# A change to a kernel

A Trainium2 kernel in raw Bass. Each change is traced through the code before it is run; then its result is given, and at the end why.

## The inputs

The reference program's inputs, by name, type and shape:

~~~text
x: float32 [16, 56, 128]
ctx_1024: float32 [16, 1500, 128]
mask_BxSxS2_if1: int32 [16, 56, 1500]
g_xattn: float32 [1]
g_ffn: float32 [1]
L0_xattn_qw: float32 [128, 128]
L0_xattn_qb: float32 [128]
L0_xattn_kw: float32 [128, 128]
L0_xattn_kb: float32 [128]
L0_xattn_vw: float32 [128, 128]
L0_xattn_vb: float32 [128]
L0_xattn_ow: float32 [128, 128]
L0_xattn_ob: float32 [128]
L0_ffn_gate_w: float32 [128, 8]
L0_ffn_bias: float32 [8]
L0_ffn_up_w: float32 [8, 128, 512]
L0_ffn_up_b: float32 [8, 512]
L0_ffn_down_w: float32 [8, 512, 128]
L0_ffn_down_b: float32 [8, 128]
L0_ffn_sw_up: float32 [128, 512]
L0_ffn_sb_up: float32 [512]
L0_ffn_sw_down: float32 [512, 128]
L0_ffn_sb_down: float32 [128]
~~~

## The kernel

This version passes the check below. Parts that the changes do not touch are left out, as marked.

~~~python
from contextlib import ExitStack
import numpy as np
import concourse.bass as bass
from concourse import mybir
ALU = mybir.AluOpType
ACT = mybir.ActivationFunctionType
F32 = mybir.dt.float32
F16 = mybir.dt.float16
I32 = mybir.dt.int32
AX = mybir.AxisListType
P = 128
B, S, D, H = 16, 56, 128, 16
DH = D // H
NK = 1500
KT = 12
KLAST = NK - (KT - 1) * P
PAIRS = H // 2
QW = 2 * S
HQ = H * S
RT = HQ // P
TOK = B * S
TT = TOK // P
MROW = 64
ONEROW = 96
QSPLIT = ONEROW - MROW
NR = S + 1
ROWS = MROW + NR
NCH = 3
CH = 512
VW = 2 * DH + 1
V_SCALE = 16.0
P_SCALE = 256.0
WIN = 4
H0 = [min(P * t // S, H - WIN) for t in range(RT)]
BIG = 32768.0
E = 8
NE = E + 1
HID = 4 * D
HC = HID // P
EPS = 1e-5
HALF = TOK // 2
def constants():
# ... lines 43 to 48 left out
    onehot = np.tile(skip.astype(np.float16) * np.float16(BIG), (1, 2 * PAIRS))
    rank = np.tile(np.arange(E, 0, -1, dtype=np.float32), (P, TT))
# ... lines 51 to 58 left out
def flamingo_kernel(nc, d, out):
    with ExitStack() as ctx:
        def sb(name, shape, dt=F32):
            return ctx.enter_context(nc.sbuf_tensor(name, shape, dt))
        def sem(name):
            return ctx.enter_context(nc.semaphore(name))
# ... lines 65 to 68 left out
        onehot = sb("onehot", [P, PAIRS * QW], F16)
        rank = sb("rank", [P, TT * E])
        w_raw = sb("w_raw", [P, 4, D])
        w_t = sb("w_t", [P, 4, D])
        q_bias = sb("q_bias", [P, D])
        k_bias = sb("k_bias", [P, 1])
        v_bias = sb("v_bias", [P, 1])
        gates = sb("gates", [P, 2])
        tanh_g = sb("tanh_g", [P, 2])
        xq = sb("xq", [P, B, D])
        stat = sb("stat", [P, B, 6])
        mv = sb("mv", [P, B, 2])
        rstd = sb("rstd", [P, B])
        lnT = sb("lnT", [P, B * NR])
        q_all = sb("q_all", [P, B, D])
        q_any = sb("q_any", [P, PAIRS, 2, 4, 2 * DH])
        q_hi = sb("q_hi", [64, 2, 4 * QW], F16)
        mask_raw = sb("mask_raw", [P, 2, NK], I32)
        mask_abs = sb("mask_abs", [P, 1])
        any_key = sb("any_key", [P, 1])
        fill = sb("fill", [P, 1])
        mask_add = sb("mask_add", [P, NK], F16)
        ctx_raw = sb("ctx_raw", [P, 2, KT, D])
        ctxT = sb("ctxT", [P, NK])
        k_hi = sb("k_hi", [P, NK], F16)
        k_lo = sb("k_lo", [P, NK], F16)
        keys = sb("keys", [P, 2, PAIRS, NK], F16)
        qrs = sb("qrs", [P, 2, PAIRS, 2, S], F16)
        ones_row = sb("ones_row", [1, NK], F16)
        q_stage = sb("q_stage", [P, PAIRS, 2, S], F16)
        v_ext = sb("v_ext", [P, 2, KT, H, VW], F16)
        pv_sum = sb("pv_sum", [P, RT * WIN, DH])
        p_hi = sb("p_hi", [P, 3, HQ], F16)
        p_lo = sb("p_lo", [P, 3, HQ], F16)
        p_scale = sb("p_scale", [P, 1])
        lo_row = sb("lo_row", [64, 1])
        max_part = sb("max_part", [QW, PAIRS, NCH])
        neg_max = sb("neg_max", [QW, PAIRS])
        probs = sb("probs", [P, 3, HQ])
# ... lines 108 to 136 left out
        k_dram = nc.dram_tensor("k_dram", (2, P, NK), F16, kind="Internal").ap()
        ring = ctx.enter_context(nc.psum_tensor("ring", [P, 3, 512], F32))
        st = ctx.enter_context(nc.psum_tensor("st", [P, 2, 2, 512], F32))
        pv = ctx.enter_context(nc.psum_tensor("pv", [P, 512], F32))
# ... lines 141 to 143 left out
        w_turned w_copied stats_done rstd_var rstd_done ln_done ln_turned ln_copied q_made q_stored
        ctx_turned ctx_copied k_made k_hi_stored k_lo_stored v_made v_stored
        mask_abs_done any_done mask_ready onehot_placed q_blanked q_spread q_hi_done q_built blocks_zeroed v_hi_stored p_hi_done p_lo_done sums_read ones_placed
        q_moved scored max_read max_merged max_turned max_copied
        st_made exps_done pv_done recip_done normed_done blocks_done attn_made attn_stored dve_step
# ... lines 149 to 152 left out
        s = {n: sem("s_" + n) for n in names}
        ctx_loaded = [sem(f"s_ctx_loaded{u}") for u in range(2)]
        mask_loaded = [sem(f"s_mask_loaded{u}") for u in range(2)]
        up_loaded = [sem(f"s_up_loaded{u}") for u in range(2)]
        down_loaded = [sem(f"s_down_loaded{u}") for u in range(2)]
        def turn(k, u):
            return k - u + 2
        keys_placed = [sem(f"s_keys_placed{c}") for c in range(NCH)]
        block = ctx.enter_context(nc.Block())
        mr = slice(MROW, ROWS)
        QA, QB = slice(MROW, ONEROW), slice(ONEROW + 1, ROWS)
        def known(k, below):
            return isinstance(k, int) and k < below
        def tile_keys(j):
            return P if j < KT - 1 else KLAST
        def chunk(c):
            return slice(c * CH, min((c + 1) * CH, NK))
        STEPS, done = [], 0
        for others, count in (("V0", 2), ("V1 T0", 1), ("V2 T1", 1), ("K0 T2", 2), ("K1", 2), ("K2", 2),
                              ("A0", 3), ("Q0 Q1", 2), ("", 3), ("", 3), ("", 3), ("M0 M1 -", 0)):
            scores = [("S", done + i) for i in range(count)]
            others = [None if x == "-" else (x[0], int(x[1])) for x in others.split()]
            STEPS.append(scores[:1] + others + scores[1:])
            done += count
        Q_STEP = STEPS.index(next(step for step in STEPS if ("Q", 0) in step))
        ORDER = [slot for step in STEPS for slot in step]
        assert done == PAIRS * NCH and len(ORDER) % 3 == 0
        RING = {slot: i % 3 for i, slot in enumerate(ORDER) if slot}
        KIND = {"V": (1, NCH, "v_stored"), "T": (2, NCH, "ctx_copied"), "K": (2, NCH, "k_lo_stored"),
                "Q": (2, 2, "q_built"), "A": (-1, 1, "attn_stored"), "S": (1, PAIRS * NCH, "max_read"),
                "M": (1, 2, "max_copied")}
        def present(slot, k):
            off = KIND[slot[0]][0]
            return not isinstance(k, int) or 0 <= k + off < B
        def ring_free(pe, k, slot):
            i = ORDER.index(slot)
            while True:
                i -= 3
                if i < 0:
                    i, k = i + len(ORDER), k - 1
                if known(k, -2):
                    return
                if ORDER[i] and present(ORDER[i], k):
                    off, count, name = KIND[ORDER[i][0]]
                    pe.wait_ge(s[name], count * (k + off) + ORDER[i][1] + 1)
                    return
        def sp_load_batch(sp, n):
            k, u = n
            src = d["ctx"][bass.ds(k, 1), :, :]
            sp.dma_start(ctx_raw[:, u, 0:KT - 1, :],
                         src[:, 0:(KT - 1) * P, :].rearrange("b (t p) d -> p (b t) d", p=P)).then_inc(ctx_loaded[u], 16)
            sp.dma_start(ctx_raw[0:KLAST, u, KT - 1, :],
                         src[:, (KT - 1) * P:NK, :].rearrange("b p d -> p (b d)")).then_inc(ctx_loaded[u], 16)
            msk = d["mask"][bass.ds(k, 1), :, :].rearrange("b q k -> q (b k)")
            sp.dma_start(mask_raw[QA, u, :], msk[0:QSPLIT, :]).then_inc(mask_loaded[u], 16)
            sp.dma_start(mask_raw[QB, u, :], msk[QSPLIT:S, :]).then_inc(mask_loaded[u], 16)
        def sp_place(sp, n, c):
            k, u = n
            if not known(k, 2):
                sp.wait_ge(s["st_made"], KT * (k - 2) + 4 * (c + 1))
            for rows in (QA, QB):
                nq = rows.stop - rows.start
                sp.dma_start(keys[rows, u, :, chunk(c)],
                             mask_add[rows, chunk(c)].unsqueeze(1).to_broadcast([nq, PAIRS, chunk(c).stop - c * CH]))\
                    .then_inc(keys_placed[c], 16)
            if c == 0:
                sp.wait_ge(s["k_spilled"], 32 * (k + 1))
            for r in range(4):
                sp.dma_start(keys[16 * r:16 * r + 16, u, :, chunk(c)],
                             k_dram[r % 2, :, chunk(c)].rearrange("(p i) k -> i p k", i=16))\
                    .then_inc(keys_placed[c], 16)
        def sp_unit(sp, b):
            k, u = b
            n = (k + 2, u)
            if not known(k, -2) and not (isinstance(k, int) and k + 2 >= B):
                sp.wait_ge(s["k_lo_stored"], NCH * (k + 3))
                sp.dma_start(k_dram[0], k_hi[:, :]).then_inc(s["k_spilled"], 16)
                sp.dma_start(k_dram[1], k_lo[:, :]).then_inc(s["k_spilled"], 16)
                if not (isinstance(k, int) and (k + 3 >= B or k + 3 < 2)):
                    sp_load_batch(sp, (k + 3, 1 - u))
                for c in range(NCH):
                    sp_place(sp, n, c)
        def pe_ctx_turn(pe, b, c):
            k, u = b
            ring_free(pe, k, ("T", c))
            if c == 0:
                pe.wait_ge(ctx_loaded[u], 16 * turn(k + 2, u))
            for i in range(4):
                j = 4 * c + i
                m = tile_keys(j)
                mm = nc.tensor.transpose(ring[:, RING[("T", c)], i * P:i * P + m],
                                         ctx_raw[0:m, u, j, :], ident[0:m, 0:m])
            mm.then_inc(s["ctx_turned"], 1)
        def pe_k(pe, b, c):
            k, u = b
            ring_free(pe, k, ("K", c))
            pe.wait_ge(s["ctx_copied"], NCH * (k + 2) + c + 1)
            w = chunk(c).stop - c * CH
            nc.tensor.matmul(ring[:, RING[("K", c)], 0:w], w_t[:, 1, :], ctxT[:, chunk(c)],
                             start=True, stop=True).then_inc(s["k_made"], 1)
        def pe_v(pe, b, c):
            k, u = b
            ring_free(pe, k, ("V", c))
            for i in range(4):
                j = 4 * c + i
                m = tile_keys(j)
                mm = nc.tensor.matmul(ring[0:m, RING[("V", c)], i * P:(i + 1) * P], ctxT[:, j * P:j * P + m],
                                      w_t[:, 2, :], start=True, stop=True)
            mm.then_inc(s["v_made"], 1)
        def pe_q_waits(pe, b):
            for g in range(2):
                ring_free(pe, b[0], ("Q", g))
            pe.wait_ge(s["q_blanked"], 2 * (b[0] + 3))
        def pe_q(pe, b, g):
            bank = ring[0:64, RING[("Q", g)], 0:4 * QW].rearrange("r (p h q) -> r p h q", p=4, h=2)
            for i in range(4):
                for h in range(2):
                    mm = nc.tensor.matmul(bank[:, i, h, :], q_any[mr, 4 * g + i, h, :, :].rearrange("q r d -> q (r d)"),
                                          skip[mr, :], start=True, stop=True)
            mm.then_inc(s["q_spread"], 1)
        def pe_score(pe, b, m):
            k, u = b
            c, p = divmod(m, PAIRS)
            w = chunk(c).stop - c * CH
            ring_free(pe, k, ("S", m))
            if m == 0:
                pe.wait_ge(s["q_moved"], k + 2)
            if p == 0:
                pe.wait_ge(keys_placed[c], 96 * (k + 2))
            nc.tensor.matmul(ring[0:QW, RING[("S", m)], 0:w],
                             qrs[0:ROWS, 1 - u, p, :, :].rearrange("r h q -> r (h q)"),
                             keys[0:ROWS, 1 - u, p, chunk(c)], start=True, stop=True).then_inc(s["scored"], 1)
        def pe_max_row(pe, b, g):
            k, u = b
            ring_free(pe, k, ("M", g))
            if g == 0:
                pe.wait_ge(s["max_merged"], k + 2)
            for i in range(4):
                mm = nc.tensor.matmul(ring[ONEROW:ONEROW + 1, RING[("M", g)], i * QW:(i + 1) * QW],
                                      neg_max[:, 4 * g + i:4 * g + i + 1], ident[0:QW, 0:QW], start=True, stop=True)
            mm.then_inc(s["max_turned"], 1)
        def pe_scores_t(pe, b, j):
            k, u = b
            m = tile_keys(j)
            if j == 0:
                pe.wait_ge(s["max_copied"], 2 * (k + 1))
            if j >= 2 or not known(k, 1):
                pe.wait_ge(s["p_hi_done"], KT * k + j - 1)
            for p in range(PAIRS):
                mm = nc.tensor.matmul(st[0:m, j % 2, p // 4, QW * (p % 4):QW * (p % 4 + 1)],
                                      keys[0:ROWS, u, p, j * P:j * P + m],
                                      qrs[0:ROWS, u, p, :, :].rearrange("r h q -> r (h q)"),
                                      start=True, stop=True)
            mm.then_inc(s["st_made"], 1)
        def pe_pv(pe, b, j):
            k, u = b
            m = tile_keys(j)
            pe.wait_ge(s["p_lo_done"], KT * k + j + 1)
            if j == 0:
                pe.wait_ge(s["v_stored"], NCH * (k + 1))
                if not known(k, 1):
                    pe.wait_ge(s["sums_read"], k)
            for t in range(RT):
                for part in (p_hi, p_lo):
                    mm = nc.tensor.matmul(pv_win[:, t, :, :].rearrange("p h w -> p (h w)"),
                                          part[0:m, j % 3, t * P:(t + 1) * P],
                                          v_ext[0:m, u, j, H0[t]:H0[t] + WIN, :].rearrange("p h w -> p (h w)"),
                                          start=(j == 0 and t == 0 and part is p_hi),
                                          stop=(j == KT - 1 and part is p_lo), skip_group_check=True)
            mm.then_inc(s["pv_done"], 1)
        def pe_attn(pe, b):
            k, u = b
            if known(-k if isinstance(k, int) else k, -B + 1):
                pe.wait_ge(s["attn_stored"], B - 1)
            else:
                ring_free(pe, k, ("A", 0))
            pe.wait_ge(s["blocks_done"], k)
            for t in range(RT):
                mm = nc.tensor.matmul(ring[:, RING[("A", 0)], 0:S], blocks[:, t, :], pick[:, t, :],
                                      start=(t == 0), stop=(t == RT - 1))
            mm.then_inc(s["attn_made"], 1)
        PE_SLOT = {"T": pe_ctx_turn, "K": pe_k, "V": pe_v, "S": pe_score, "M": pe_max_row,
                   "Q": pe_q, "A": lambda pe, b, c: pe_attn(pe, b)}
        def attends(k):
            return not isinstance(k, int) or k >= 0
        LAG = 2
        def pe_unit(pe, b):
            k, u = b
            for j in range(KT):
                if attends(k):
                    pe_scores_t(pe, b, j)
                if j == Q_STEP and present(("Q", 0), k):
                    pe_q_waits(pe, b)
                for slot in STEPS[j]:
                    if slot and slot[0] != "M" and present(slot, k):
                        PE_SLOT[slot[0]](pe, b, slot[1])
                if j >= LAG and attends(k):
                    pe_pv(pe, b, j - LAG)
                if j < LAG and attends(k - 1) and not known(k, 1):
                    pe_pv(pe, (k - 1, 1 - u), KT - LAG + j)
            for g in range(2):
                if present(("M", g), k):
                    pe_max_row(pe, b, g)
        def act_ctx(act, b, c):
            k, u = b
            act.wait_ge(s["ctx_turned"], NCH * (k + 2) + c + 1)
            if not known(k, -1):
                act.wait_ge(s["v_made"], NCH * (k + 1) + c + 1)
            w = chunk(c).stop - c * CH
            nc.scalar.activation(ctxT[:, chunk(c)], ring[:, RING[("T", c)], 0:w],
                                 ACT.Copy).then_inc(s["ctx_copied"], 1)
        def act_k_hi(act, b, c):
            k, u = b
            act.wait_ge(s["k_made"], NCH * (k + 2) + c + 1)
            if c == 0 and not known(k, -1):
                for x in keys_placed:
                    act.wait_ge(x, 96 * (k + 2))
            w = chunk(c).stop - c * CH
            nc.scalar.activation(k_hi[:, chunk(c)], ring[:, RING[("K", c)], 0:w], ACT.Identity,
                                 bias=k_bias[:, 0:1]).then_inc(s["k_hi_stored"], 1)
        def v_parts(b, c):
            v = 1 - b[1]
            src = ring[:, RING[("V", c)], :].rearrange("p (n w) -> p n w", w=DH)
            full = 4 if c < NCH - 1 else 3
            dst = v_ext[:, v, 4 * c:4 * c + full, :, :].rearrange("p i h w -> p (i h) w")
            out_ = [(src[:, 0:full * H, :], dst)]
            if c == NCH - 1:
                out_.append((src[0:KLAST, 3 * H:4 * H, :], v_ext[0:KLAST, v, KT - 1, :, :]))
            return out_
        def act_v(act, b, c):
            k, u = b
            act.wait_ge(s["v_made"], NCH * (k + 1) + c + 1)
            if not known(k, 1):
                act.wait_ge(s["pv_done"], KT * (k - 1) + 4 * (c + 1))
            for src, dst in v_parts(b, c):
                op = nc.scalar.activation(dst[:, :, 0:DH], src, ACT.Copy, scale=V_SCALE)
            op.then_inc(s["v_hi_stored"], 1)
        def act_query(act, b):
            k, u = b
            act.wait_ge(s["any_done"], 2 * (k + 3))
            if not known(k, -1):
                act.wait_ge(s["q_spread"], 2 * (k + 2))
            for h in range(2):
                nc.scalar.activation(q_any[mr, :, h, :, h * DH:(h + 1) * DH],
                                     q_all[mr, bass.ds(k + 2, 1), :].rearrange("q b (p d) -> q (b p) d", p=PAIRS)
                                     [:, :, h * DH:(h + 1) * DH].unsqueeze(2).to_broadcast([NR, PAIRS, 4, DH]),
                                     ACT.Copy, scale=any_key[mr, 0:1]).then_inc(s["q_blanked"], 1)
        def act_q_hi(act, b, g):
            k, u = b
            act.wait_ge(s["q_spread"], 2 * (k + 2) + g + 1)
            if not known(k, -1):
                act.wait_ge(s["q_built"], 2 * (k + 1) + g + 1)
            nc.scalar.activation(q_hi[:, g, :], ring[0:64, RING[("Q", g)], 0:4 * QW], ACT.Copy,
                                 scale=lo_row[:, 0:1]).then_inc(s["q_hi_done"], 1)
        def act_attn(act, b):
            k, u = b
            act.wait_ge(s["attn_made"], k)
            nc.scalar.activation(attnT[:, bass.ds((k - 1) * S, S)], ring[:, RING[("A", 0)], 0:S], ACT.Identity,
                                 bias=v_bias[:, 0:1]).then_inc(s["attn_stored"], 1)
        def act_max_row(act, b, g):
            k, u = b
            act.wait_ge(s["max_turned"], 2 * (k + 1) + g + 1)
            nc.scalar.activation(qrs[ONEROW:ONEROW + 1, 1 - u, 4 * g:4 * g + 4, :, :].rearrange("r p h q -> r (p h q)"),
                                 ring[ONEROW:ONEROW + 1, RING[("M", g)], 0:4 * QW],
                                 ACT.Copy).then_inc(s["max_copied"], 1)
        def act_exp(act, b, j):
            k, u = b
            m = tile_keys(j)
            act.wait_ge(s["st_made"], KT * k + j + 1)
            if j >= 3 or not known(k, 1):
                act.wait_ge(s["pv_done"], KT * k + j - 2)
            nc.scalar.activation(probs[0:m, j % 3, :].rearrange("p (h c) -> p h c", h=2),
                                 st[0:m, j % 2, :, 0:HQ // 2], ACT.Exp, bias=p_scale[0:m, 0:1])\
                .then_inc(s["exps_done"], 1)
        def act_exp_hi(act, b, j):
            m = tile_keys(j)
            nc.scalar.activation(p_hi[0:m, j % 3, :].rearrange("p (h c) -> p h c", h=2),
                                 st[0:m, j % 2, :, 0:HQ // 2], ACT.Exp, bias=p_scale[0:m, 0:1])\
                .then_inc(s["p_hi_done"], 1)
        ACT_SLOT = {"T": act_ctx, "K": act_k_hi, "V": act_v,
                    "Q": act_q_hi, "A": lambda act, b, c: act_attn(act, b)}
        def act_unit(act, b):
            k, u = b
            for j in range(KT):
                if j == Q_STEP - 1 and present(("Q", 0), k):
                    act_query(act, b)
                if attends(k):
                    act_exp(act, b, j)
                for slot in STEPS[j]:
                    if slot and slot[0] in ACT_SLOT and present(slot, k):
                        ACT_SLOT[slot[0]](act, b, slot[1])
                if attends(k):
                    act_exp_hi(act, b, j)
            for g in range(2):
                if present(("M", g), k):
                    act_max_row(act, b, g)
        def dve_mask(dve, b):
            k, u = b
            dve.wait_ge(mask_loaded[u], 16 * turn(k + 2, u))
            nc.vector.tensor_reduce(mask_abs[mr, :], mask_raw[mr, u, :], AX.X, ALU.max,
                                    apply_absolute_value=True).then_inc(s["mask_abs_done"], 1)
            dve.wait_ge(s["mask_abs_done"], k + 3)
            if not known(k, -1):
                dve.wait_ge(s["q_blanked"], 2 * (k + 2))
                dve.wait_ge(s["onehot_placed"], k + 2)
            nc.vector.tensor_scalar(any_key[mr, :], mask_abs[mr, :], 0.0, None,
                                    ALU.is_gt).then_inc(s["any_done"], 1)
            dve.wait_ge(s["any_done"], 2 * (k + 2) + 1)
            nc.vector.tensor_scalar(fill[mr, :], any_key[mr, :], -BIG, None, ALU.mult).then_inc(s["any_done"], 1)
            dve.wait_ge(s["any_done"], 2 * (k + 2) + 2)
            if not known(k, -1):
                for x in keys_placed:
                    dve.wait_ge(x, 96 * (k + 2))
            nc.vector.tensor_scalar(mask_add[mr, :], mask_raw[mr, u, :], 0.0, fill[mr, 0:1],
                                    ALU.is_equal, ALU.mult).then_inc(s["mask_ready"], 1)
        def dve_k_lo(dve, b, c):
            k, u = b
            dve.wait_ge(s["k_hi_stored"], NCH * (k + 2) + c + 1)
            w = chunk(c).stop - c * CH
            nc.vector.scalar_tensor_tensor(out=k_lo[:, chunk(c)], in0=ring[:, RING[("K", c)], 0:w],
                                           scalar=k_bias[:, 0:1], in1=k_hi[:, chunk(c)],
                                           op0=ALU.add, op1=ALU.subtract).then_inc(s["k_lo_stored"], 1)
        def dve_v_lo(dve, b, c):
            k, u = b
            dve.wait_ge(s["v_hi_stored"], NCH * (k + 1) + c + 1)
            for src, dst in v_parts(b, c):
                op = nc.vector.scalar_tensor_tensor(out=dst[:, :, DH:2 * DH], in0=src, scalar=V_SCALE,
                                                    in1=dst[:, :, 0:DH], op0=ALU.mult, op1=ALU.subtract)
            op.then_inc(s["v_stored"], 1)
        def dve_q(dve, b, g):
            k, u = b
            dve.wait_ge(s["q_hi_done"], 2 * (k + 2) + g + 1)
            if g == 0 and not known(k, -1):
                dve.wait_ge(s["q_moved"], k + 2)
            nc.vector.tensor_tensor(q_stage[0:64, 4 * g:4 * g + 4, :, :].rearrange("r p h q -> r (p h q)"),
                                    ring[0:64, RING[("Q", g)], 0:4 * QW], q_hi[:, g, :],
                                    ALU.subtract).then_inc(s["q_built"], 1)
        def dve_move_q(dve, b):
            k, u = b
            dve.wait_ge(s["q_built"], 2 * (k + 2))
            dve.wait_ge(s["onehot_placed"], k + 2)
            if not known(k, 1):
                dve.wait_ge(s["st_made"], KT * k)
            nc.vector.tensor_copy(qrs[0:ROWS, 1 - u, :, :, :].rearrange("r p h q -> r (p h q)"),
                                  q_stage[0:ROWS, :, :, :].rearrange("r p h q -> r (p h q)"))\
                .then_inc(s["q_moved"], 1)
        def dve_max(dve, b, m):
            k, u = b
            c, p = divmod(m, PAIRS)
            w = chunk(c).stop - c * CH
            dve.wait_ge(s["scored"], PAIRS * NCH * (k + 1) + m + 1)
            nc.vector.tensor_reduce(max_part[:, p, c:c + 1], ring[0:QW, RING[("S", m)], 0:w], AX.X,
                                    ALU.max).then_inc(s["max_read"], 1)
        def dve_merge_max(dve, b):
            k, u = b
            dve.wait_ge(s["max_read"], PAIRS * NCH * (k + 2))
            if not known(k, 0):
                dve.wait_ge(s["max_turned"], 2 * (k + 1))
            nc.vector.tensor_reduce(neg_max[:, :], max_part[:, :, :], AX.X, ALU.max,
                                    negate=True).then_inc(s["max_merged"], 1)
        def dve_norm(dve, b):
            k, u = b
            dve.wait_ge(s["pv_done"], KT * k)
            nc.vector.reciprocal(recip[:, :], pv_win[:, :, WIN - 1, VW - 1:VW]).then_inc(s["recip_done"], 1)
            nc.vector.tensor_reduce(pv_sum[:, :, :].rearrange("p n w -> p (n w)"),
                                    pv_win[:, :, :, 0:2 * DH].rearrange("p t h (v w) -> p (t h) w v", v=2),
                                    AX.X, ALU.add).then_inc(s["sums_read"], 1)
            dve.wait_ge(s["recip_done"], k)
            dve.wait_ge(s["sums_read"], k)
            if not known(k, 2):
                dve.wait_ge(s["blocks_done"], k - 1)
            nc.vector.tensor_tensor(normed[:, :, :].rearrange("p t (h w) -> p t h w", h=WIN),
                                    pv_sum[:, :, :].rearrange("p (t h) w -> p t h w", t=RT),
                                    recip[:, :].unsqueeze(2).unsqueeze(3).to_broadcast([P, RT, WIN, DH]),
                                    ALU.mult).then_inc(s["normed_done"], 1)
        DVE_SLOT = {"K": dve_k_lo, "S": dve_max, "V": dve_v_lo, "Q": dve_q}
        def dve_unit(dve, b):
            k, u = b
            if present(("V", 0), k):
                dve_move_q(dve, b)
            for j in range(KT):
                if j == 2 and present(("A", 0), k):
                    dve_norm(dve, b)
                if j == 3 and present(("K", 0), k):
                    dve_mask(dve, b)
                for slot in STEPS[j]:
                    if slot and slot[0] in DVE_SLOT and present(slot, k):
                        DVE_SLOT[slot[0]](dve, b, slot[1])
            if present(("S", 0), k):
                dve_merge_max(dve, b)
        def pool_blocks(pool, b):
            k, u = b
            pool.wait_ge(s["normed_done"], k)
            if not known(k, 2):
                pool.wait_ge(s["attn_made"], k - 1)
            for t in range(RT):
                op = nc.gpsimd.tensor_tensor(blocks[:, t, DH * H0[t]:DH * (H0[t] + WIN)], normed[:, t, :],
                                             own[:, t, :], ALU.mult)
            op.then_inc(s["blocks_done"], 1)
        def pool_onehot(pool, b):
            k, u = b
            pool.wait_ge(s["any_done"], 2 * (k + 3))
            if not known(k, -1):
                pool.wait_ge(s["q_moved"], k + 2)
            if attends(k):
                pool.wait_ge(s["p_lo_done"], KT * k + Q_STEP)
            nc.gpsimd.tensor_tensor(q_stage[mr, :, :, :].rearrange("r p h q -> r (p h q)"), onehot[mr, :],
                                    any_key[mr, 0:1].to_broadcast([NR, PAIRS * QW]),
                                    ALU.mult).then_inc(s["onehot_placed"], 1)
        def pool_p_lo(pool, b, j):
            k, u = b
            m = tile_keys(j)
            if j == Q_STEP and present(("Q", 0), k):
                pool.wait_ge(s["onehot_placed"], k + 3)
            pool.wait_ge(s["p_hi_done"], KT * k + j + 1)
            nc.gpsimd.tensor_tensor(p_lo[0:m, j % 3, :], probs[0:m, j % 3, :], p_hi[0:m, j % 3, :],
                                    ALU.subtract).then_inc(s["p_lo_done"], 1)
        def pool_unit(pool, b):
            k, u = b
            for j in range(KT):
                if j == Q_STEP and present(("Q", 0), k):
                    pool_onehot(pool, b)
                if attends(k):
                    pool_p_lo(pool, b, j)
                if j == 3 and present(("A", 0), k):
                    pool_blocks(pool, b)
        def units(eng, unit):
            for k in (-2, -1, 0):
                unit(eng, (k, k % 2))
            with eng.Fori(1, B - 4, 2) as i:
                for v in range(2):
                    unit(eng, (eng.snap(i + v), 1 - v))
            for k in (B - 3, B - 2, B - 1):
                unit(eng, (k, k % 2))
        down_banks = [[ring[:, 0, :], ring[:, 1, :]], [ring[:, 2, :], pv[:, :]]]
        TILES = [range(0, 4), range(4, TT)]
        def sp_expert(sp, e, v):
            if e >= 2:
                sp.wait_ge(s["up_made"], HC * (e - 1))
            sp.dma_start(up_w[:, v, :], d["up_w"][bass.ds(e, 1), :, :].rearrange("e k i -> k (e i)"))\
                .then_inc(up_loaded[v], 16)
            if e >= 2:
                sp.wait_ge(s["down_made"], 2 * (e - 1))
            sp.dma_start(down_w[:, v, :, :],
                         d["down_w"][bass.ds(e, 1), :, :].rearrange("e (c i) h -> i (e c) h", c=HC))\
                .then_inc(down_loaded[v], 16)
        def pe_up(pe, e, v):
            pe.wait_ge(up_loaded[v], 8 * turn(e, v))
            for c in range(HC):
                if not isinstance(e, int) or 4 * e + c >= 2:
                    pe.wait_ge(s["hidden_done"], HC * e + c - 1)
                for h in range(2):
                    mm = nc.tensor.matmul(st[:, c % 2, h, 0:HALF], up_w[:, v, c * P:(c + 1) * P],
                                          xnT[:, h * HALF:(h + 1) * HALF], start=True, stop=True)
                mm.then_inc(s["up_made"], 1)
        def act_gelu(act, e, v):
            for c in range(HC):
                act.wait_ge(s["up_made"], HC * e + c + 1)
                if c == 0 and (not isinstance(e, int) or e >= 2):
                    act.wait_ge(s["down_made"], 2 * (e - 1))
                nc.scalar.activation(hidden[:, v, c, :].rearrange("p (h t) -> p h t", h=2),
                                     st[:, c % 2, :, 0:HALF], ACT.Gelu,
                                     bias=up_bias[:, bass.ds(e * HC + c, 1)]).then_inc(s["hidden_done"], 1)
        def pe_down(pe, e, v):
            pe.wait_ge(down_loaded[v], 8 * turn(e, v))
            pe.wait_ge(s["hidden_done"], HC * (e + 1))
            for h in range(2):
                if not isinstance(e, int) or e >= 2:
                    pe.wait_ge(s["mixed"], 2 * (e - 2) + h + 1)
                for i, t in enumerate(TILES[h]):
                    for c in range(HC):
                        mm = nc.tensor.matmul(down_banks[v][h][:, i * P:(i + 1) * P],
                                              hidden[:, v, c, t * P:(t + 1) * P], down_w[:, v, c, :],
                                              start=(c == 0), stop=(c == HC - 1))
                mm.then_inc(s["down_made"], 1)
        def dve_mix(dve, e, v):
            for h in range(2):
                dve.wait_ge(s["down_made"], 2 * e + h + 1)
                if not isinstance(e, int) or e >= 1:
                    dve.wait_ge(s["mixed"], 2 * (e - 1) + h + 1)
                for i, t in enumerate(TILES[h]):
                    op = nc.vector.scalar_tensor_tensor(out=acc[:, t, :], in0=down_banks[v][h][:, i * P:(i + 1) * P],
                                                        scalar=route[:, bass.ds(e, 1), t:t + 1]
                                                        .rearrange("p e t -> p (e t)"),
                                                        in1=acc[:, t, :], op0=ALU.mult, op1=ALU.add)
                op.then_inc(s["mixed"], 1)
        @block.sync
        def _(sp):
# ... lines 641 to 645 left out
            sp_load_batch(sp, (0, 0))
            sp.dma_start(q_bias[mr, :], d["qb"].unsqueeze(0).to_broadcast([NR, D])).then_inc(s["consts_loaded"], 16)
            sp.dma_start(k_bias[:, :], d["kb"].unsqueeze(1)).then_inc(s["consts_loaded"], 16)
            sp.dma_start(v_bias[:, :], d["vb"].unsqueeze(1)).then_inc(s["consts_loaded"], 16)
            sp.dma_start(onehot[mr, :], d["c_onehot"]).then_inc(s["consts_loaded"], 16)
            sp.dma_start(skip[mr, :], d["c_skip"]).then_inc(s["weights_loaded"], 16)
            sp.dma_start(pick[:, :, :], d["c_pick"]).then_inc(s["consts_loaded"], 16)
            sp.dma_start(own[:, :, :], d["c_own"]).then_inc(s["consts_loaded"], 16)
            sp_load_batch(sp, (1, 1))
            sp.wait_ge(s["ones_set"], 4)
            sp.dma_start(keys[ONEROW:ONEROW + 1, :, :, :].rearrange("r u p k -> r (u p) k"),
                         ones_row[:, :].unsqueeze(1).to_broadcast([1, 2 * PAIRS, NK])).then_inc(s["ones_placed"], 16)
            sp.dma_start(x_tok[:, :, :], d["x"].rearrange("b q d -> (b q) d").rearrange("(t p) d -> p t d", p=P))\
                .then_inc(s["ffn_consts"], 16)
# ... lines 660 to 678 left out
        NFFN = 9
        NCONST = 6
        @block.scalar
        def _(act):
# ... lines 683 to 685 left out
            act.wait_ge(s["stats_done"], 2 * B + 1)
            nc.scalar.activation(rstd[mr, :], rstd[mr, :], ACT.Sqrt).then_inc(s["rstd_var"], 1)
            act.wait_ge(s["ln_turned"], 1)
            nc.scalar.activation(lnT[:, 0:8 * NR], ring[:, 1, 0:8 * NR], ACT.Copy).then_inc(s["ln_copied"], 1)
            act.wait_ge(s["ln_turned"], 2)
            nc.scalar.activation(lnT[:, 8 * NR:16 * NR], ring[:, 2, 0:8 * NR], ACT.Copy).then_inc(s["ln_copied"], 1)
            act.wait_ge(s["consts_loaded"], 16 * NCONST)
            act.wait_ge(s["ones_set"], 4)
# ... lines 694 to 705 left out
            act.wait_ge(s["bias_turned"], 1)
            nc.scalar.activation(up_bias[:, :], ring[:, 0, 0:NE * HC], ACT.Copy).then_inc(s["bias_copied"], 1)
            act.wait_ge(s["score_raw"], 1)
            nc.scalar.activation(score[:, :, :], score[:, :, :], ACT.Sigmoid).then_inc(s["score_done"], 1)
# ... lines 710 to 794 left out
        def _(dve):
# ... lines 796 to 804 left out
            for b in range(B):
                nc.vector.bn_stats(stat[mr, b, :], xq[mr, b, :]).then_inc(s["stats_done"], 1)
            for b in range(B):
                dve.wait_ge(s["stats_done"], B if b == 0 else B + b)
                nc.vector.bn_aggr(mv[mr, b, :], stat[mr, b, :]).then_inc(s["stats_done"], 1)
            dve.wait_ge(s["stats_done"], 2 * B)
            nc.vector.tensor_scalar(rstd[mr, :], mv[mr, :, 1:2].rearrange("p b o -> p (b o)"), EPS, None,
                                    ALU.add).then_inc(s["stats_done"], 1)
            dve.wait_ge(s["rstd_var"], 1)
            nc.vector.reciprocal(rstd[mr, :], rstd[mr, :]).then_inc(s["rstd_done"], 1)
            dve.wait_ge(s["rstd_done"], 1)
            for b in range(B):
# ... lines 817 to 831 left out
            for h in range(2):
                t0, t1 = TILES[h][0], TILES[h][-1] + 1
                dve.wait_ge(s["projected"], h + 1)
                nc.vector.tensor_tensor(xn[:, t0:t1, :],
                                        down_banks[0][h][:, 0:(t1 - t0) * P].rearrange("p (t d) -> p t d", d=D),
                                        o_bias[:, :].unsqueeze(1).to_broadcast([P, t1 - t0, D]),
                                        ALU.add).then_inc(s["x1_step"], 1)
            for h in range(2):
                t0, t1 = TILES[h][0], TILES[h][-1] + 1
                dve.wait_ge(s["x1_step"], h + 1)
                nc.vector.scalar_tensor_tensor(out=x_tok[:, t0:t1, :], in0=xn[:, t0:t1, :], scalar=tanh_g[:, 0:1],
                                               in1=x_tok[:, t0:t1, :], op0=ALU.mult,
                                               op1=ALU.add).then_inc(s["x1_done"], 1)
            for t in range(TT):
                if t in (0, 4):
# ... lines 847 to 852 left out
            nc.vector.tensor_scalar(ln_rstd[:, :], ln_mv[:, :, 1:2].rearrange("p t o -> p (t o)"), EPS, None,
                                    ALU.add).then_inc(s["ffn_var"], 1)
            dve.wait_ge(s["ffn_ln_done"], 1)
            nc.vector.reciprocal(ln_rstd[:, :], ln_rstd[:, :]).then_inc(s["ffn_var"], 1)
# ... lines 857 to 861 left out
            nc.vector.tensor_tensor(score[:, :, :], ring[:, 1, 0:TT * E].rearrange("p (t e) -> p t e", e=E),
                                    gate_b[:, :].unsqueeze(1).to_broadcast([P, TT, E]),
                                    ALU.add).then_inc(s["score_raw"], 1)
            dve.wait_ge(s["score_done"], 1)
            steps = [0]
            def then(op):
                op.then_inc(s["route_step"], 1)
                steps[0] += 1
                dve.wait_ge(s["route_step"], steps[0])
            def over_experts(v):
                return v.unsqueeze(2).to_broadcast([P, TT, E])
# ... lines 873 to 889 left out
            nc.vector.tensor_tensor(route[:, 0:E, :].rearrange("p e t -> p t e"), pick1[:, :, :], pick2[:, :, :],
                                    ALU.add).then_inc(s["route_done"], 1)
            for h in range(2):
                t0, t1 = TILES[h][0], TILES[h][-1] + 1
# ... lines 894 to 905 left out
            nc.vector.tensor_reduce(tmpv[:, :], acc[:, :, :], AX.X, ALU.max,
                                    apply_absolute_value=True).then_inc(s["out_step"], 1)
            dve.wait_ge(s["out_step"], 1)
            nc.vector.tensor_scalar(tmpv[:, :], tmpv[:, :], 0.1, 1e-6, ALU.mult, ALU.add).then_inc(s["out_step"], 1)
            dve.wait_ge(s["out_step"], 2)
            nc.vector.reciprocal(tmpv[:, :], tmpv[:, :]).then_inc(s["out_step"], 1)
# ... lines 912 to 921 left out
        def _(pool):
            nc.gpsimd.memset(mask_raw[ONEROW:ONEROW + 1, :, :], 1).then_inc(s["blocks_zeroed"], 1)
            pool.wait_ge(s["blocks_zeroed"], 1)
            nc.gpsimd.memset(q_any[mr, :, :, :, :], 0.0).then_inc(s["blocks_zeroed"], 1)
            pool.wait_ge(s["blocks_zeroed"], 2)
            nc.gpsimd.memset(blocks[:, :, :], 0.0).then_inc(s["blocks_zeroed"], 1)
            pool.wait_ge(s["blocks_zeroed"], 3)
            pool.wait_ge(s["consts_loaded"], 16 * NCONST)
            pool.wait_ge(s["q_stored"], 1)
            units(pool, pool_unit)
            pool_blocks(pool, (B, 0))
_INS = {
# ... lines 934 to 938 left out
def kernel(**inputs):
# ... lines 940 to 949 left out
    for k, a in arrays.items():
        feeds["in_" + k] = a
        aps[k] = nc.dram_tensor("in_" + k, a.shape, mybir.dt.from_np(a.dtype), kind="ExternalInput").ap()
    out = nc.dram_tensor("out_0", (B, S, D), F32, kind="ExternalOutput").ap()
# ... lines 954 to 957 left out
~~~

## The check

Each version is built for the chip and then run in the instruction-level simulator with its race detector on. The run must end, and the outputs must be finite and agree with the reference within bounds. A version can fail by a data race, a semaphore race, a deadlock, NaN or inf, wrong values, a read of memory that it has not written, or a refusal by the build. The simulator fills memory that was never written with NaN and refuses most reads of bytes that still belong to an earlier tile. The race detector takes semaphore waits and drains, with what follows from them, as order. Queue order serves between TensorE's matmuls and transposes, except in the row-tile case below; on another engine it does not order a compute instruction's write after an earlier compute instruction's read, whatever the distance. It also counts as data races, when nothing orders them, two engines on one PSUM bank and 32-partition quadrant, reads included; two matmuls from different row tiles of one tiling mode into one bank and quadrant; and two Pool instructions in which different Q7 cores both read or both write the same 16 partitions, the cores being counted from each operand's start partition. A wait on an engine's compute instruction covers its earlier compute instructions. Most reads of SBUF or PSUM bytes last written under another tensor's name are refused, padding included.

## Change 1, to the kernel above

~~~diff
--- before.py
+++ after.py
@@ -84,7 +84,7 @@
         q_any = sb("q_any", [P, PAIRS, 2, 4, 2 * DH])
         q_hi = sb("q_hi", [64, 2, 4 * QW], F16)
         mask_raw = sb("mask_raw", [P, 2, NK], I32)
-        mask_abs = sb("mask_abs", [P, 1])
+        mask_abs = sb("mask_abs", [P, 2])
         any_key = sb("any_key", [P, 1])
         fill = sb("fill", [P, 1])
         mask_add = sb("mask_add", [P, NK], F16)
@@ -168,8 +168,8 @@
         def chunk(c):
             return slice(c * CH, min((c + 1) * CH, NK))
         STEPS, done = [], 0
-        for others, count in (("V0", 2), ("V1 T0", 1), ("V2 T1", 1), ("K0 T2", 2), ("K1", 2), ("K2", 2),
-                              ("A0", 3), ("Q0 Q1", 2), ("", 3), ("", 3), ("", 3), ("M0 M1 -", 0)):
+        for others, count in (("V0", 2), ("V1 T0", 1), ("V2 T1", 1), ("T2 K0", 2), ("K1", 3), ("K2", 3),
+                              ("A0", 3), ("Q0", 2), ("Q1", 3), ("", 3), ("", 1), ("M0 M1 -", 0)):
             scores = [("S", done + i) for i in range(count)]
             others = [None if x == "-" else (x[0], int(x[1])) for x in others.split()]
             STEPS.append(scores[:1] + others + scores[1:])
@@ -259,9 +259,8 @@
                 mm = nc.tensor.matmul(ring[0:m, RING[("V", c)], i * P:(i + 1) * P], ctxT[:, j * P:j * P + m],
                                       w_t[:, 2, :], start=True, stop=True)
             mm.then_inc(s["v_made"], 1)
-        def pe_q_waits(pe, b):
-            for g in range(2):
-                ring_free(pe, b[0], ("Q", g))
+        def pe_q_waits(pe, b, g):
+            ring_free(pe, b[0], ("Q", g))
             pe.wait_ge(s["q_blanked"], 2 * (b[0] + 3))
         def pe_q(pe, b, g):
             bank = ring[0:64, RING[("Q", g)], 0:4 * QW].rearrange("r (p h q) -> r p h q", p=4, h=2)
@@ -341,18 +340,16 @@
             for j in range(KT):
                 if attends(k):
                     pe_scores_t(pe, b, j)
-                if j == Q_STEP and present(("Q", 0), k):
-                    pe_q_waits(pe, b)
+                for g in range(2):
+                    if ("Q", g) in STEPS[j] and present(("Q", g), k):
+                        pe_q_waits(pe, b, g)
                 for slot in STEPS[j]:
-                    if slot and slot[0] != "M" and present(slot, k):
+                    if slot and present(slot, k):
                         PE_SLOT[slot[0]](pe, b, slot[1])
                 if j >= LAG and attends(k):
                     pe_pv(pe, b, j - LAG)
                 if j < LAG and attends(k - 1) and not known(k, 1):
                     pe_pv(pe, (k - 1, 1 - u), KT - LAG + j)
-            for g in range(2):
-                if present(("M", g), k):
-                    pe_max_row(pe, b, g)
         def act_ctx(act, b, c):
             k, u = b
             act.wait_ge(s["ctx_turned"], NCH * (k + 2) + c + 1)
@@ -361,15 +358,6 @@
             w = chunk(c).stop - c * CH
             nc.scalar.activation(ctxT[:, chunk(c)], ring[:, RING[("T", c)], 0:w],
                                  ACT.Copy).then_inc(s["ctx_copied"], 1)
-        def act_k_hi(act, b, c):
-            k, u = b
-            act.wait_ge(s["k_made"], NCH * (k + 2) + c + 1)
-            if c == 0 and not known(k, -1):
-                for x in keys_placed:
-                    act.wait_ge(x, 96 * (k + 2))
-            w = chunk(c).stop - c * CH
-            nc.scalar.activation(k_hi[:, chunk(c)], ring[:, RING[("K", c)], 0:w], ACT.Identity,
-                                 bias=k_bias[:, 0:1]).then_inc(s["k_hi_stored"], 1)
         def v_parts(b, c):
             v = 1 - b[1]
             src = ring[:, RING[("V", c)], :].rearrange("p (n w) -> p n w", w=DH)
@@ -429,46 +417,54 @@
             nc.scalar.activation(p_hi[0:m, j % 3, :].rearrange("p (h c) -> p h c", h=2),
                                  st[0:m, j % 2, :, 0:HQ // 2], ACT.Exp, bias=p_scale[0:m, 0:1])\
                 .then_inc(s["p_hi_done"], 1)
-        ACT_SLOT = {"T": act_ctx, "K": act_k_hi, "V": act_v,
+        ACT_SLOT = {"T": act_ctx, "V": act_v, "M": act_max_row,
                     "Q": act_q_hi, "A": lambda act, b, c: act_attn(act, b)}
         def act_unit(act, b):
             k, u = b
             for j in range(KT):
-                if j == Q_STEP - 1 and present(("Q", 0), k):
-                    act_query(act, b)
                 if attends(k):
                     act_exp(act, b, j)
+                if j == Q_STEP - 2 and present(("Q", 0), k):
+                    act_query(act, b)
                 for slot in STEPS[j]:
                     if slot and slot[0] in ACT_SLOT and present(slot, k):
                         ACT_SLOT[slot[0]](act, b, slot[1])
                 if attends(k):
                     act_exp_hi(act, b, j)
-            for g in range(2):
-                if present(("M", g), k):
-                    act_max_row(act, b, g)
-        def dve_mask(dve, b):
-            k, u = b
-            dve.wait_ge(mask_loaded[u], 16 * turn(k + 2, u))
-            nc.vector.tensor_reduce(mask_abs[mr, :], mask_raw[mr, u, :], AX.X, ALU.max,
-                                    apply_absolute_value=True).then_inc(s["mask_abs_done"], 1)
-            dve.wait_ge(s["mask_abs_done"], k + 3)
+        def dve_mask_max(dve, b, h):
+            k, u = b
+            if h == 0:
+                dve.wait_ge(mask_loaded[u], 16 * turn(k + 2, u))
+            nc.vector.tensor_reduce(mask_abs[mr, h:h + 1], mask_raw[mr, u, h * NK // 2:(h + 1) * NK // 2], AX.X,
+                                    ALU.max, apply_absolute_value=True).then_inc(s["mask_abs_done"], 1)
+        def dve_any(dve, b):
+            k, u = b
+            dve.wait_ge(s["mask_abs_done"], 2 * (k + 3))
             if not known(k, -1):
                 dve.wait_ge(s["q_blanked"], 2 * (k + 2))
                 dve.wait_ge(s["onehot_placed"], k + 2)
-            nc.vector.tensor_scalar(any_key[mr, :], mask_abs[mr, :], 0.0, None,
-                                    ALU.is_gt).then_inc(s["any_done"], 1)
+            nc.vector.tensor_scalar(any_key[mr, :], mask_abs[mr, 0:1], mask_abs[mr, 1:2], 0.0,
+                                    ALU.max, ALU.is_gt).then_inc(s["any_done"], 1)
             dve.wait_ge(s["any_done"], 2 * (k + 2) + 1)
             nc.vector.tensor_scalar(fill[mr, :], any_key[mr, :], -BIG, None, ALU.mult).then_inc(s["any_done"], 1)
+        def dve_mask(dve, b):
+            k, u = b
             dve.wait_ge(s["any_done"], 2 * (k + 2) + 2)
             if not known(k, -1):
                 for x in keys_placed:
                     dve.wait_ge(x, 96 * (k + 2))
             nc.vector.tensor_scalar(mask_add[mr, :], mask_raw[mr, u, :], 0.0, fill[mr, 0:1],
                                     ALU.is_equal, ALU.mult).then_inc(s["mask_ready"], 1)
-        def dve_k_lo(dve, b, c):
-            k, u = b
+        def dve_k(dve, b, c):
+            k, u = b
+            dve.wait_ge(s["k_made"], NCH * (k + 2) + c + 1)
+            if c == 0 and not known(k, -1):
+                for x in keys_placed:
+                    dve.wait_ge(x, 96 * (k + 2))
+            w = chunk(c).stop - c * CH
+            nc.vector.tensor_scalar(k_hi[:, chunk(c)], ring[:, RING[("K", c)], 0:w], k_bias[:, 0:1], None,
+                                    ALU.add).then_inc(s["k_hi_stored"], 1)
             dve.wait_ge(s["k_hi_stored"], NCH * (k + 2) + c + 1)
-            w = chunk(c).stop - c * CH
             nc.vector.scalar_tensor_tensor(out=k_lo[:, chunk(c)], in0=ring[:, RING[("K", c)], 0:w],
                                            scalar=k_bias[:, 0:1], in1=k_hi[:, chunk(c)],
                                            op0=ALU.add, op1=ALU.subtract).then_inc(s["k_lo_stored"], 1)
@@ -525,7 +521,7 @@
                                     pv_sum[:, :, :].rearrange("p (t h) w -> p t h w", t=RT),
                                     recip[:, :].unsqueeze(2).unsqueeze(3).to_broadcast([P, RT, WIN, DH]),
                                     ALU.mult).then_inc(s["normed_done"], 1)
-        DVE_SLOT = {"K": dve_k_lo, "S": dve_max, "V": dve_v_lo, "Q": dve_q}
+        DVE_SLOT = {"K": dve_k, "S": dve_max, "V": dve_v_lo, "Q": dve_q}
         def dve_unit(dve, b):
             k, u = b
             if present(("V", 0), k):
@@ -533,11 +529,16 @@
             for j in range(KT):
                 if j == 2 and present(("A", 0), k):
                     dve_norm(dve, b)
-                if j == 3 and present(("K", 0), k):
-                    dve_mask(dve, b)
                 for slot in STEPS[j]:
                     if slot and slot[0] in DVE_SLOT and present(slot, k):
                         DVE_SLOT[slot[0]](dve, b, slot[1])
+                if present(("K", 0), k):
+                    if j in (0, 1):
+                        dve_mask_max(dve, b, j)
+                    if j == 2:
+                        dve_any(dve, b)
+                    if j == 3:
+                        dve_mask(dve, b)
             if present(("S", 0), k):
                 dve_merge_max(dve, b)
         def pool_blocks(pool, b):
~~~

### Trace

1. The diff, in order.
   - `mask_abs` grows to [P, 2], 4 bytes more per partition.
   - The STEPS table moves T2 before K0, splits Q0 and Q1 over steps 7 and 8, and changes the score counts, so RING banks move.
   - `pe_q_waits` takes one g. `pe_unit` runs M inside step 11.
   - `act_k_hi` goes. `dve_k` writes `k_hi` and then `k_lo`.
   - ACT_SLOT gains M. `act_query` moves to j=5, after `act_exp`.
   - `dve_mask` splits into two half maxima (j=0, 1), `dve_any` (j=2) and `dve_mask` (j=3), each after its step's slots.

2. The table. Counts 2+1+1+2+3+3+3+2+3+3+1+0 = 24, which equals PAIRS*NCH. ORDER has 24 + 14 named slots + 1 None = 39, a multiple of 3.
   Indices: V0 1, V1 4, T0 5, V2 7, T1 8, T2 10, K0 11, K1 14, K2 18, A0 22, Q0 26, Q1 29, S23 35, M0 36, M1 37, None 38.
   Banks (i % 3): T0, T1, K0, K1, Q0, Q1 in 2; T2, V and A0 in 1; K2 in 0; M0 in 0, M1 in 1. Q_STEP stays 7. Step 11 is `[] + [M0, M1, None]`, and each unit guards with `if slot and`.

3. Does every reuse of a bank still wait for its last reader? Unit 5: Q0 (26) looks at S13 (23), Q1 (29) at Q0 and waits `q_built` 2*7+1, S20 (32) at Q1 with 2*7+2, M0 at S21, and S1 skips None to S23.
   First trip, k=-2: T0 returns by `known(k, -2)`, T1 waits `ctx_copied` 1, T2 and K2 return with no wait. T2 comes after T1's wait on ACT, so it has the `ctx_copied` 1 that the old K0 had in bank 1. K2 is now the first user of bank 0. Its prologue user is in lines left out; K0 and K1 before it have waited `ctx_copied` 1 and 2 and read `w_t`.
   k=-1: S0 walks back to K2 of unit -2 (`k_lo_stored` 3), V0 to T2 (`ctx_copied` 3), S1 to Q1 (`q_built` 2). Each names the last reader.

4. Can A0 in bank 1 collide at the end? Unit 15 has only A0, which walks back to M1 of unit 14 (`max_copied` 32). `pe_attn(B)` waits `attn_stored` 15, which is unit 15's A0 being read. The projection must take `attnT`, so it needs the last store; the PE tail itself is left out. Nothing printed breaks.

5. Does Q1's hoisted wait stall PE? At j=8 PE wants `q_built` from Q0. DVE does S15 then Q0; Q0 wants `q_hi_done`, given by ACT at j=7 after `act_exp(7)`, which wants `pv_done` 12k+5, and pv(4) is issued at j=6. Q0's `q_blanked` 2(k+3) comes from ACT at j=5, which wants `any_done` 2(k+3) from DVE at j=2. No cycle. Q tiles start at row 64 while S uses rows 0 to 120, but bank 2 changes hands only through `max_read` and `q_built`.

6. Does M inside step 11 deadlock? PE: scores_t(11), M0, M1, pv(9). M0 wants `max_merged`, which DVE gives after S23 (PE step 10). ACT: exp(11) wants `pv_done` 12k+9, pv(8) at j=10; then M, then exp_hi(11). pv(9) wants p_lo(9), which needs p_hi(9), issued earlier. Merge wants `max_turned` 2(k+1) from the previous unit. Closed.
   ACT writes `qrs` row 96 after `max_turned`, and PE's scores precede those matmuls; a wait on PE's later instruction covers them.

7. `dve_k`. Operands: PSUM input, fp32 pointer scalar, fp16 SBUF output: one PSUM tensor, legal. The `k_lo` operation waits `k_hi_stored` NCH*(k+2)+c+1, incremented by DVE itself, so the read-after-write that the Trainium skill warns of on VectorE is ordered.
   Is `k_bias` loaded? The old order came through ACT's `consts_loaded` wait. Now `k_made` follows PE's wait on `ctx_copied`, an ACT copy queued after `act.wait_ge(s["consts_loaded"], 16 * NCONST)`, as T's copy belongs to ACT's units. That position is consistent with the printed prologue, though the call itself is left out.
   Overwriting `k_hi` and `k_lo`: c=0 waits every `keys_placed` at 96(k+2), placed by DMAs issued after `k_spilled` was waited for. So the spills and the `k_dram` reads of the last batch are over. Unit -1 waits 96, which is 32 + 64 from unit -2.

8. What went with `act_k_hi`? ACT no longer waits `k_made`. Its later overwrite of `ctxT` waits `v_made` NCH*(k+1)+c+1, and V of unit k follows K of unit k-1 on PE, so the K reads are covered. PE's reuse of K's bank waits `k_lo_stored`, now by the only engine that reads it. SP's wait on `k_lo_stored` covers both `k_hi` and `k_lo`, and `dve_mask` at j=3 precedes K2 at step 5, so `mask_add` is ready as well. `sp_place` is partly left out and nothing rests on more.

9. The mask halves: columns 0:750 and 750:1500. `mask_loaded[u]` is waited at h=0; at k=3, u=1 it wants 16*(5-1+2) = 96, three loads of 32. SP issued that load in unit k-1. Moving the read to j=0 skips no earlier DVE wait in unit -2, since no DVE slot precedes it there.
   `mask_abs_done` gains 2 per unit: 2(k+3) is 2 at k=-2 and 4 at k=-1. Both columns are written on rows `mr` before `dve_any`. Max with a pointer scalar then is_gt 0.0 gives the old value; input and scalar start at partition 64.

10. Write after read on DVE. `mask_abs` in unit k against `dve_any` in k-1: DVE waited `any_done` 2(k+1)+1, the completion of that read. `fill` against the previous `dve_mask`: K1 of that unit waits `k_hi_stored` from a later DVE instruction, covering it. `any_key` against ACT and Pool: `q_blanked` 2(k+2) and `onehot_placed` k+2 stay. `mask_add` keeps its `keys_placed` waits. `mask_raw[1-u]` is reloaded after `k_lo_stored` of unit k, past unit k-1's reads.

11. `act_query` at j=5 still waits `q_spread` 2(k+2) before overwriting `q_any`, and Pool's onehot waits are unchanged. S8 and S16 want `keys_placed` of the previous unit, already reached before SP can start the next placement, because K0 waited for it.

12. No fault is met in the printed lines. The riskiest new access is `dve_k` overwriting `k_hi` that a spill DMA read; the c=0 `keys_placed` wait closes it. Remaining doubt sits in the left-out prologue and tail users of banks 0 and 1. Forecast: the version passes.

Verdict before the run: it passes the check (chance of passing: 86 in 100).

### Result

The version passed the check.

## Why change 1 passed

A near version deadlocked:

~~~text
DeadlockException: Deadlock detected!
simulate(): machine quiescent with 11 timeline(s) still parked — deadlock:
  Core 0: DVE waits for ACT, ACT waits for PE, PE waits for DVE.
  The program has branches, so an instruction said to be still to come may never run.
  Core 0: DVE is stuck at I-4389 (TensorTensor, kernel.py:483): s_q_hi_done (Sem128) is 0 and must be >= 1. ACT I-374 (Activation, kernel.py:393) would add 1, but ACT is stuck at it; 11 more instructions would add to it.
[cut]
~~~

From that version to this one:

~~~diff
--- before.py
+++ after.py
@@ -260,7 +260,6 @@
                                       w_t[:, 2, :], start=True, stop=True)
             mm.then_inc(s["v_made"], 1)
-        def pe_q_waits(pe, b):
-            for g in range(2):
-                ring_free(pe, b[0], ("Q", g))
+        def pe_q_waits(pe, b, g):
+            ring_free(pe, b[0], ("Q", g))
             pe.wait_ge(s["q_blanked"], 2 * (b[0] + 3))
         def pe_q(pe, b, g):
@@ -342,6 +341,7 @@
                 if attends(k):
                     pe_scores_t(pe, b, j)
-                if j == Q_STEP and present(("Q", 0), k):
-                    pe_q_waits(pe, b)
+                for g in range(2):
+                    if ("Q", g) in STEPS[j] and present(("Q", g), k):
+                        pe_q_waits(pe, b, g)
                 for slot in STEPS[j]:
                     if slot and present(slot, k):
~~~

The delicate place is Q1's bank. In the new ORDER, Q0 is index 26 and Q1 index 29, three apart, so both use bank 2. `ring_free` for Q1 therefore steps back to Q0 of the same unit and waits for `q_built` at 2(k+2)+1, which is 1 in unit -2.

That count needs PE to issue Q0, ACT to run `act_q_hi` and DVE to run `dve_q`. What keeps it right is `if ("Q", g) in STEPS[j] and present(("Q", g), k):` with `pe_q_waits(pe, b, g)`. Q0's waits come at j=7, Q0 is then issued, and Q1's waits come at j=8.

The near version ran both waits at `if j == Q_STEP and present(("Q", 0), k):`, through `for g in range(2):`, before Q0 was issued. DVE's TensorTensor I-4389 needed `s_q_hi_done` 1. ACT I-374 would add it, but ACT waited for PE, likely for `q_spread`, and PE waited for DVE, likely for `q_built` 1; the cut message does not name those two waits.

In the kernel before the change Q0 and Q1 sat at 24 and 25, in different banks, so hoisting both was harmless. The rule comes from the code; the message confirms the ring of three engines.

On a chip. No chip run of this version is shown, and a pass in the simulator leaves that open.

The trace in hindsight. The forecast was right. Step 5 decided it: Q0 runs at j=7, and its `q_built` chain is complete without the wait that PE meets at j=8. It did not say that the split of `pe_q_waits` is what allows this.

Step 5 is false in "bank 2 changes hands only through `max_read` and `q_built`". T1 hands bank 2 to K0 through `ctx_copied`, and T0 hands it to T1 the same way; K0 hands it to K1 through `k_lo_stored`. Step 8 is false in "`sp_place` is partly left out": the function is printed whole, and no left-out mark stands in it. Step 7 is too broad in "placed by DMAs issued after `k_spilled` was waited for": for chunk 0 the two mask DMAs are issued before that wait, but the count of 96 per batch still needs the four `k_dram` DMAs that follow it, so the conclusion holds.

Step 12 named the `k_hi` overwrite as riskiest; the near run points to Q1's wait. Steps 3, 4 and 7 rested partly on left-out prologue and tail lines. The pass settles in the simulator their doubts about bank 0's first use and the projection.

To carry over. When a slot table is reordered, recompute which earlier slot each bank wait resolves to, and check that a wait hoisted ahead of a step does not name a slot that the same engine issues later.
